# A change to a kernel

A Trainium2 kernel in Tile. Each change is traced through the code before it is run; then its result is given, and at the end why.

## The inputs

The reference program's inputs, by name, type and shape:

~~~text
x: float32 [4, 256, 256]
ctx_1024: float32 [4, 4096, 256]
mask_BxS2_bk0: bool [4, 4096]
L0_xattn_Wq_w: float32 [1024, 256]
L0_xattn_Wq_b: float32 [1024]
L0_xattn_out_w: float32 [256, 1024]
L0_xattn_out_b: float32 [256]
L0_attn_pos: float32 [511, 1, 256]
L0_attn_in_proj_weight: float32 [768, 256]
L0_attn_in_proj_bias: float32 [768]
L0_attn_pos_proj_weight: float32 [256, 256]
L0_attn_pos_proj_bias: float32 [256]
L0_attn_out_proj_weight: float32 [256, 256]
L0_attn_out_proj_bias: float32 [256]
L0_attn_r_w_bias: float32 [16, 16]
L0_attn_r_r_bias: float32 [16, 16]
L0_ffn_g_shared: float32 [256]
L0_ffn_W1_s: float32 [2, 256, 1024]
L0_ffn_b1_s: float32 [2, 1024]
L0_ffn_W2_s: float32 [2, 1024, 256]
L0_ffn_b2_s: float32 [2, 256]
L0_ffn_g_routed: float32 [256]
L0_ffn_W1_r: float32 [8, 256, 1024]
L0_ffn_b1_r: float32 [8, 1024]
L0_ffn_W2_r: float32 [8, 1024, 256]
L0_ffn_b2_r: float32 [8, 256]
L0_ffn_centroids: float32 [256, 8]
L1_xattn_Wq: float32 [256, 256]
L1_xattn_bq: float32 [256]
L1_xattn_Wkv: float32 [256, 512]
L1_xattn_bkv: float32 [512]
L1_xattn_Wo: float32 [256, 256]
L1_xattn_bo: float32 [256]
L1_attn_Wq: float32 [256, 256]
L1_attn_bq: float32 [256]
L1_attn_Wk: float32 [256, 256]
L1_attn_bk: float32 [256]
L1_attn_Wv: float32 [256, 256]
L1_attn_bv: float32 [256]
L1_attn_Wo: float32 [256, 256]
L1_attn_bo: float32 [256]
L1_attn_W1: float32 [256, 1024]
L1_attn_b1: float32 [1024]
L1_attn_W2: float32 [1024, 256]
L1_attn_b2: float32 [256]
L1_attn_g1: float32 [256]
L1_attn_beta1: float32 [256]
L1_attn_g2: float32 [256]
L1_attn_beta2: float32 [256]
L1_ffn_Wq: float32 [256, 256]
L1_ffn_bq: float32 [256]
L1_ffn_Wk: float32 [256, 256]
L1_ffn_bk: float32 [256]
L1_ffn_Wv: float32 [256, 256]
L1_ffn_bv: float32 [256]
L1_ffn_Wo: float32 [256, 256]
L1_ffn_bo: float32 [256]
L1_ffn_g1: float32 [256]
L1_ffn_be1: float32 [256]
L1_ffn_g2: float32 [256]
L1_ffn_be2: float32 [256]
L1_ffn_Wg: float32 [256, 8]
L1_ffn_bg: float32 [8]
L1_ffn_We: float32 [8, 256, 256]
L1_ffn_bexp: float32 [8, 256]
~~~

## The kernel

This version passes the check below. Parts that the changes do not touch are left out, as marked.

~~~python
from contextlib import ExitStack
import numpy as np
import concourse.bacc as bacc
import concourse.bass as bass
import concourse.tile as tile
from concourse import mybir
from concourse.bass_utils import run_bass_kernel_spmd
from concourse.masks import make_identity
F32 = mybir.dt.float32
U8 = mybir.dt.uint8
AF = mybir.ActivationFunctionType
ALU = mybir.AluOpType
AX = mybir.AxisListType
P = 128
B = 4
S = 256
NT = B * S
TT = NT // P
D = 256
DC = D // P
NK = 4096
H = 16
HD = D // H
G = 4
SLAB = 512
NS = NK // SLAB
KC = NK // P
FF = 1024
FC = FF // P
NE = 8
SLOT_TILES = (2 * NT + NE * (P - 1)) // P
EPS = 1e-5
EPS_RMS = float(np.finfo(np.float32).eps)
MASKED = -1e30
UNITS = 4
UNIT_MASK = (HD, 0)
UNIT_MAX = (HD + 1, 1)
VW = HD + 1
# ... lines 39 to 56 left out
COL_AT, N_COLS = _at(COLS)
ROW_AT, N_ROWS = _at(ROWS)
CONST_AT, N_CONSTS = _at(CONSTS)
class Net:
# ... lines 61 to 66 left out
        self.small = pool("small", 2)
        self.act = None
        self.n = 0
        self.turn = 0
        self.ident = self.const.tile([P, P], F32, name="ident")
        make_identity(nc, self.ident)
        self.cols = self.const.tile([P, N_COLS], F32, name="cols")
# ... lines 74 to 76 left out
        self.ones = self.const.tile([1, P], F32, name="ones")
# ... lines 78 to 80 left out
    def block(self, ctx, name, sc=(2, 2), mm=3):
        psum = bass.MemoryType.PSUM
        new = lambda n, bufs, **kw: ctx.enter_context(
            self.tc.tile_pool(name=f"{name}_{n}", bufs=bufs, reuse_waits="tile", **kw)
        )
        self.ps_sc = new("ps_sc", sc[0], space=psum)
        self.sc_banks = sc[1]
        self.ps_mm = new("ps_mm", mm, space=psum)
        self.ps_o = new("ps_o", 1, space=psum)
        self.act = new("sb", 1)
        return self.act
    def col(self, name, i=0):
        at = COL_AT[name].start + i
        return self.cols[:, at : at + 1]
    def row(self, name):
        at = ROW_AT[name]
        n = at.stop - at.start
        return self.load(self.act, name, [1, n], self.a["rows"][:, at])
    def konst(self, name):
        return self.consts[:, CONST_AT[name]]
    def name(self, what):
        self.n += 1
        return f"{what}_{self.n}"
    def mm_tile(self, what="mm"):
        return self.ps_mm.tile([P, 512], F32, tag="mm", name=self.name(what))
    def sc_tile(self, what="sc"):
        return self.ps_sc.tile([P, self.sc_banks, 512], F32, tag="sc", name=self.name(what))
    def load(self, pool, name, shape, src, tag=None, bufs=None):
# ... lines 109 to 111 left out
    def load_w(self, pool, name, tag=None, bufs=None):
        src = self.a[name]
        k, n = src.shape
        return self.load(pool, name, [P, k // P, n], src.rearrange("(k p) n -> p k n", p=P), tag, bufs)
    def evacuate(self, dst, src, bias=None):
        self.turn ^= 1
        if self.turn:
            if bias is None:
                self.nc.vector.tensor_copy(dst, src)
            else:
                self.nc.vector.tensor_scalar(dst, src, bias, None, ALU.add)
        elif bias is None:
            self.nc.scalar.copy(dst, src)
        else:
            self.nc.scalar.activation(dst, src, AF.Identity, bias=bias)
    def contract(self, out, pairs, bias=None):
        nc = self.nc
        if bias is not None:
            pairs = [*pairs, (self.ones[:, : out.shape[0]], bias)]
        for i, (w, m) in enumerate(pairs):
            nc.tensor.matmul(out, w, m, start=i == 0, stop=i == len(pairs) - 1)
    def rsqrt(self, v, eps):
        nc = self.nc
        n = v.shape[1]
        tiles = [self.small.tile([P, n], F32, tag=f"rs{i}", name=self.name(f"rs{i}")) for i in range(4)]
        ve, s, r, t = tiles
# ... lines 138 to 146 left out
    def normed(self, x, out, tiles=range(TT)):
        nc = self.nc
        n = len(tiles)
        stats = self.small.tile([P, n, 6], F32, tag="bn", name=self.name("bn"))
        mv = self.small.tile([P, n, 2], F32, tag="mv", name=self.name("mv"))
        for k, i in enumerate(tiles):
            nc.vector.bn_stats(stats[:, k, :], x[:, i, :])
            nc.vector.bn_aggr(mv[:, k, :], stats[:, k, :])
        rstd = self.rsqrt(mv[:, :, 1], EPS)
        for k, i in enumerate(tiles):
            nc.vector.tensor_scalar(
                out[:, i, :], x[:, i, :], mv[:, k, 0:1], rstd[:, k : k + 1], ALU.subtract, ALU.mult
            )
        return out
    def tokens(self, what, pool=None, bufs=None):
        return (pool or self.act).tile([P, TT, D], F32, tag=what, name=self.name(what), bufs=bufs)
    def transposed(self, src, what, scale=None, shift=None, pool=None):
        nc = self.nc
        out = (pool or self.act).tile([P, DC, NT], F32, tag=what, name=self.name(what))
        for q in range(TT // 4):
            for c in range(DC):
                ps = self.mm_tile("tr")
                for k in range(4):
                    nc.tensor.transpose(
                        ps[:, k * P : (k + 1) * P], src[:, 4 * q + k, c * P : (c + 1) * P], self.ident
                    )
                dst = out[:, c, q * 512 : (q + 1) * 512]
                if scale is None:
                    self.evacuate(dst, ps)
                elif shift is None:
                    nc.vector.tensor_scalar(dst, ps, self.col(scale, c), None, ALU.mult)
                else:
                    nc.vector.tensor_scalar(dst, ps, self.col(scale, c), self.col(shift, c), ALU.mult, ALU.add)
# ... lines 180 to 199 stand in the diff
    def halves(self, dsts, ps, bias, m, scalar_only=False):
        nc = self.nc
        for half, dst in enumerate(dsts):
            b, own = self.col(bias, 2 * m + half), self.col("half", half)
            if half and not scalar_only:
# ... lines 205 to 217 stand in the diff
        self.contract(ps[0:1, :D], [*pairs, (self.ones[:, :1], self.row(bias))])
        row = self.act.tile([1, D], F32, tag="ob", name=self.name("ob"))
        self.nc.scalar.copy(row, ps[0:1, :D])
        return row
    def negated_maxima(self, pool):
        out = []
        for half in range(2):
            out.append(pool.tile([P, S // P, P], F32, tag=f"negm{half}", name=self.name("negm")))
            self.nc.gpsimd.memset(out[half], 0.0)
        return out
    def turned(self, ps, src):
        for t in range(S // P):
            self.nc.tensor.transpose(ps[:, t * P : (t + 1) * P], src[:, t, :], self.ident)
        return ps[:, :S]
    def sums(self, pool, acc, o):
        nc = self.nc
        ps = acc[:, S : S + 4 * (S // P)]
        for t in range(S // P):
            nc.tensor.matmul(
                ps[:, 4 * t : 4 * t + 4], o[:, t * P : (t + 1) * P], self.konst("pick"), start=True, stop=True
            )
        rec = pool.tile([P, S // P, 4], F32, tag="rec", name=self.name("rec"), bufs=2)
        nc.vector.reciprocal(rec, ps.rearrange("p (t j) -> p t j", j=4))
        wide = pool.tile([P, S // P, P], F32, tag="wide", name=self.name("wide"), bufs=2)
        nc.gpsimd.tensor_copy(
# ... lines 243 to 321 stand in the diff
        into(first + i, ps[:, :D])
    def l0_xattn(self, x):
        nc, a = self.nc, self.a
        with ExitStack() as ctx:
            pool = self.block(ctx, "x0")
            wq = self.load_w(pool, "x0_wqT")
            xn = self.normed(x, self.tokens("xn"))
            xT = self.transposed(xn, "xT")
            qT = pool.tile([P, 8, NT], F32, name="x0_qT")
            for p in range(8):
                for n in range(2):
                    ps = self.mm_tile("q")
                    cols = slice(n * 512, (n + 1) * 512)
                    self.contract(ps, [(wq[:, k, p * P : (p + 1) * P], xT[:, k, cols]) for k in range(DC)])
                    self.evacuate(qT[:, p, cols], ps, self.col("x0_qb", p))
            wo = self.load_w(pool, "x0_woT")
            x_out = x
            brow = self.load(pool, "x0_qb", [1, 1024], a["x0_qb"])
            ob = self.row("x0_ob")
            for b in range(B):
                prod = self.sc_tile("gram")
                for n in range(4):
                    t = pool.tile([P, 8, D + 1], F32, tag="ctx", name=self.name("ctx"), bufs=3)
# ... lines 345 to 366 left out
                sums = pool.tile([1, 2, 1024], F32, tag="sums", name=self.name("sums"), bufs=2)
# ... lines 368 to 418 left out
    def l0_attn(self, x):
        nc, a = self.nc, self.a
        with ExitStack() as ctx:
# ... lines 422 to 431 left out
            NR = 2 * B - 1
# ... lines 433 to 462 left out
                ps = self.mm_tile("bd")
# ... lines 464 to 515 left out
        mul, add = ALU.mult, ALU.add
        n = [0]
        def new(shape, dtype=F32, into=pool):
            n[0] += 1
            return into.tile(shape, dtype, name=self.name(f"place{n[0]}"))
        by_expert = lambda t: t.unsqueeze(1).to_broadcast([P, TT, NE])
        flat = chosen.rearrange("p t e -> p (t e)")
        ps = self.mm_tile("rank")
        nc.tensor.matmul(ps[:, : TT * NE], self.konst("below"), flat, start=True, stop=True)
        nc.tensor.matmul(ps[:, TT * NE : 2 * TT * NE], self.all_ones, flat, start=True, stop=True)
        sums = ps[:, : 2 * TT * NE].rearrange("p (a t e) -> p a t e", a=2, e=NE)
# ... lines 527 to 532 left out
        step = new([P, NE, NE])
# ... lines 534 to 537 left out
        tiles, base, end = new([P, NE]), new([P, NE]), new([P, NE])
# ... lines 539 to 545 left out
        nc.vector.scalar_tensor_tensor(pos, by_expert(base), float(P), pos, op0=mul, op1=add)
        slots = new([P, 2, TT], mybir.dt.uint32, into=kept)
        shares = new([P, 2, TT], into=kept)
        wide = lambda t: t.unsqueeze(2).to_broadcast([P, TT, NE])
        for side, (shift, pick) in enumerate(((-2.0 * SLOT_TILES * P, ALU.min), (1.0, ALU.max))):
# ... lines 551 to 561 left out
            past, self.konst("tiles").unsqueeze(2).to_broadcast(every), end.unsqueeze(1).to_broadcast(every), ALU.is_ge
# ... lines 563 to 567 left out
            past, expert.unsqueeze(2).to_broadcast(every), self.konst("tiles")[:, :NE].unsqueeze(1).to_broadcast(every),
# ... lines 569 to 571 left out
        where = new([P, SLOT_TILES], mybir.dt.int32, into=kept)
        nc.vector.tensor_copy(where, expert)
        each = [P, SLOT_TILES, FC, NE]
        part = pool.tile(each, F32, tag="h", name=self.name("part"), bufs=2)
        first = self.cols[:, COL_AT["f0_b1"]][:, : NE * FC].rearrange("p (e f) -> p f e", f=FC)
# ... lines 577 to 579 left out
        bias = new([P, SLOT_TILES, FC], into=kept)
        nc.vector.tensor_reduce(bias, part, AX.X, add)
        return slots, shares, where, bias
    def l0_ffn(self, x):
        nc, a = self.nc, self.a
        with ExitStack() as ctx:
# ... lines 586 to 600 left out
            with self.tc.tile_pool(name="f0_shared", bufs=1, reuse_waits="tile") as first:
# ... lines 602 to 621 left out
                total = self.small.tile([P, TT], F32, tag="total", name=self.name("total"))
# ... lines 623 to 645 left out
                    ps = self.mm_tile("gT")
                    nc.tensor.transpose(ps[: NE + 2, :P], gates[:, i, :], self.ident)
                    gT = self.small.tile([NE + 2, P], F32, tag="gT", name=self.name("gT"))
                    nc.scalar.copy(gT, ps[: NE + 2, :P])
                    ps = self.mm_tile("b2")
# ... lines 651 to 680 left out
            tiles = ctx.enter_context(self.tc.tile_pool(name="f0_tiles", bufs=1, reuse_waits="tile"))
# ... lines 682 to 684 left out
                src = tiles.tile([P, D], F32, tag="row", name=self.name("row"), bufs=4)
# ... lines 686 to 719 left out
                ps = self.mm_tile("ro")
# ... lines 721 to 749 left out
    def l1_xattn(self, x):
        nc, a = self.nc, self.a
        UN = B * UNITS
        STEPS = KC // 2
        ALL = UN * STEPS
        AHEAD = STEPS + 2
        HALF = NK // 2
        with ExitStack() as ctx:
# ... lines 758 to 769 left out
            with self.tc.tile_pool(name="x1_in", bufs=1, reuse_waits="tile") as first:
# ... lines 771 to 782 left out
            main = ctx.enter_context(self.tc.tile_pool(name="x1_main", bufs=1, reuse_waits="tile"))
# ... lines 784 to 857 left out
                qm[un] = main.tile([P, S], F32, tag="qm", name=self.name("qm"), bufs=2)
                nc.vector.tensor_add(qm[un], self.turned(self.mm_tile("nm"), negm[u % 2]), q[:, b, u, :])
            def into(i, ps):
                nc.vector.tensor_add(x[:, i, :], ps, x[:, i, :])
# ... lines 862 to 888 left out
                sc_bank, mm_bank = lambda: self.sc_tile()[:, 0, :], lambda: self.mm_tile("mx")
# ... lines 890 to 898 left out
                    probs[j] = main.tile([P, 512], F32, tag="probs", name=self.name("probs"), bufs=8)
# ... lines 900 to 902 left out
                        mx[un2] = main.tile([P, S // P, 4, NS], F32, tag="mx", name=self.name("mx"), bufs=2)
                    nc.vector.tensor_reduce(mx[un2][:, k2 % 2, j, k2 // 2 : k2 // 2 + 1], bd[j], AX.X, ALU.max)
            def weigh(t, probs, acc):
                un, k = divmod(t, STEPS)
                b, u = divmod(un, UNITS)
                for c in range(2):
                    chunk = 2 * k + c
                    for j in range(4):
                        at = (chunk % VC * H + 8 * (u // 2) + 4 * (u % 2) + j) * VW
                        nc.tensor.matmul(
# ... lines 913 to 917 left out
                            tile_position=(0, 32 * j),
                        )
            with self.tc.manual_schedule():
# ... lines 921 to 924 left out
                last = acc = rec = None
                for t in range(-AHEAD, ALL + 2):
                    probs, o = {}, None
                    on, ahead = 0 <= t < ALL, t + AHEAD < ALL
# ... lines 929 to 934 left out
                    if last:
                        if (t - 1) % STEPS == 0:
                            acc = self.ps_o.tile([P, 512], F32, tag="o", name=self.name("acc"))
                        weigh(t - 1, last, acc)
                        if t % STEPS == 0:
                            o = main.tile([P, S], F32, tag="osb", name=self.name("osb"), bufs=2)
                            nc.scalar.copy(o, acc[:, :S])
                    if on and ahead:
                        rows(t, (2, 3), (0, 1), probs)
                    fill(t)
                    un, k = divmod(t + AHEAD, STEPS)
                    if k == STEPS - 1 and un < UN:
                        close_maxima(un)
                    if k == 0 and 0 < un <= UN:
                        turn_maxima(un - 1)
                    if rec is not None:
                        b, u = divmod(rec[0], UNITS)
                        nc.vector.tensor_mul(q[:, b, u, :], rec[1], self.turned(self.mm_tile("rec"), rec[2]))
                        rec = None
                        if u == UNITS - 1:
                            for i in range(S // P):
                                self.project_out(q[:, b], wo, ob, i, into, 2 * b)
                    if o is not None:
# ... lines 958 to 1126 stand in the diff
        net = Net(ctx, tc, a, out)
        x = net.tokens("x", net.res)
        tiled = lambda ap: ap.rearrange("(t p) d -> p t d", p=P)
# ... lines 1130 to 1136 stand in the diff
    return out.reshape(H * 32, w.shape[1])
def _heads_col(b):
    out = np.zeros((H, 32), b.dtype)
    out[:, :HD] = b.reshape(H, HD)
    return out.reshape(G, P).T
def _pairs(w):
    return w.reshape(*w.shape[:-1], -1, 2)[..., ::-1].reshape(w.shape)
def _col(b):
    return b.reshape(-1, P).T
def _constants():
    out = np.zeros((P, N_CONSTS), np.float32)
    at = lambda name: out[:, CONST_AT[name]]
    p = np.arange(P)
    at("pick")[32 * np.arange(4) + HD, np.arange(4)] = 1.0
    at("heads")[p, p // HD] = 1.0
    e = np.arange(NE * NE)
    at("before")[:, e % NE < e // NE] = 1.0
    at("below")[:] = p[:, None] < p[None, :]
    at("bounds")[:] = P * np.arange(NE)
    at("tiles")[:] = np.arange(SLOT_TILES)
    return out
def _turns():
    turns = np.zeros((P, 2, 2, S), np.float32)
# ... lines 1160 to 1163 left out
    for half in range(2):
        for j in range(4):
            for i in range(HD):
                row = 32 * j + HD * half + i
# ... lines 1168 to 1173 left out
def _unit_col(b, one=None):
    out = np.zeros((UNITS, 4, 32), np.float32)
    for u in range(UNITS):
        low = HD * (u % 2)
# ... lines 1178 to 1188 left out
    cols = {
        "x0_qb": _col(i["L0_xattn_Wq_b"]),
        "a0_qb": _col(in_b[:D]), "a0_rr": _col(i["L0_attn_r_r_bias"]), "a0_pb": _col(i["L0_attn_pos_proj_bias"]),
        "f0_gs": _col(i["L0_ffn_g_shared"]), "f0_gr": _col(i["L0_ffn_g_routed"]),
        "f0_b1": _col(np.concatenate([i["L0_ffn_b1_r"], i["L0_ffn_b1_s"]])),
        "half": _halves(), "one": _unit_col(np.zeros(H * HD), UNIT_MAX)[:, :2],
# ... lines 1195 to 1204 left out
    rows = {
        "x0_ob": i["L0_xattn_out_b"], "a0_ob": i["L0_attn_out_proj_bias"],
        "x1_ob": i["L1_xattn_bo"], "a1_ob": i["L1_attn_bo"], "a1_b2": i["L1_attn_b2"],
        "f1_ob": i["L1_ffn_bo"], "f1_bg": i["L1_ffn_bg"],
    }
    row = lambda *parts: np.concatenate([p.reshape(-1) for p in parts])[None, :]
# ... lines 1211 to 1256 left out
~~~

## The check

Each version is built for the chip and then run in the instruction-level simulator with its race detector on. The run must end, and the outputs must be finite and agree with the reference within bounds. A version can fail by a data race, a semaphore race, a deadlock, NaN or inf, wrong values, a read of memory that it has not written, or a refusal by the build. The simulator fills memory that was never written with NaN and refuses most reads of bytes that still belong to an earlier tile. Tile gives a tile its slot at its first write; tiles of one tag take their slots in the order in which the code first writes them, while other ready work may be reordered; a deadlock over slots is found when the kernel is built. The race detector takes semaphore waits and drains, with what follows from them, as order. Queue order serves between TensorE's matmuls and transposes, except in the row-tile case below; on another engine it does not order a compute instruction's write after an earlier compute instruction's read, whatever the distance. It also counts as data races, when nothing orders them, two engines on one PSUM bank and 32-partition quadrant, reads included; two matmuls from different row tiles of one tiling mode into one bank and quadrant; and two Pool instructions in which different Q7 cores both read or both write the same 16 partitions, the cores being counted from each operand's start partition. A wait on an engine's compute instruction covers its earlier compute instructions. Most reads of SBUF or PSUM bytes last written under another tensor's name are refused, padding included.

## Change 1, to the kernel above

~~~diff
--- before.py
+++ after.py
@@ -180,20 +180,21 @@
         return out
     def top2(self, score, logit, pool=None):
         nc = self.nc
-        shape = [P, TT, NE, NE]
+        n = score.shape[1]
+        shape = [P, n, NE, NE]
         pool = pool or self.act
         more, same = (pool.tile(shape, F32, tag=f"top{i}", name=self.name(f"top{i}")) for i in range(2))
         other = lambda t: t.unsqueeze(2).to_broadcast(shape)
         own = lambda t: t.unsqueeze(3).to_broadcast(shape)
         flat = lambda t: t.rearrange("p t e j -> p t (e j)")
-        before = self.konst("before").unsqueeze(1).to_broadcast([P, TT, NE * NE])
+        before = self.konst("before").unsqueeze(1).to_broadcast([P, n, NE * NE])
         nc.vector.tensor_tensor(more, other(logit), own(logit), ALU.is_gt)
         nc.vector.tensor_tensor(same, other(score), own(score), ALU.is_equal)
-        step = pool.tile([P, TT, NE * NE], F32, tag="top2", name=self.name("top2"))
+        step = pool.tile([P, n, NE * NE], F32, tag="top2", name=self.name("top2"))
         nc.vector.tensor_tensor(step, before, flat(more), ALU.subtract)
         nc.vector.tensor_mul(step, step, flat(same))
         nc.vector.tensor_add(step, step, flat(more))
-        rank = self.small.tile([P, TT, NE], F32, tag="rank", name=self.name("rank"))
+        rank = pool.tile([P, n, NE], F32, tag="rank", name=self.name("rank"))
         nc.vector.tensor_reduce(rank, step.rearrange("p t (e j) -> p t e j", j=NE), AX.X, ALU.add)
         nc.vector.tensor_scalar(rank, rank, 2.0, None, ALU.is_lt)
         return rank
@@ -205,13 +206,6 @@
                 nc.vector.tensor_scalar(dst, ps, own, b, ALU.mult, ALU.add)
             else:
                 nc.scalar.activation(dst, ps, AF.Identity, bias=b, scale=own)
-    def project_heads(self, w, x, bias, out):
-        for n in range(x.shape[2] // 512):
-            cols = slice(n * 512, (n + 1) * 512)
-            for m in range(DC):
-                ps = self.mm_tile("ph")
-                self.contract(ps, [(w[:, k, m * P : (m + 1) * P], x[:, k, cols]) for k in range(DC)])
-                self.halves([out[:, 2 * m + h, cols] for h in range(2)], ps, bias, m)
     def output_row(self, w, value_bias, bias):
         ps = self.mm_tile("ob")
         pairs = [(self.col(value_bias, u), w[:, u, :]) for u in range(UNITS)]
@@ -243,79 +237,6 @@
             wide.rearrange("p t (j c) -> p t j c", c=32), rec.unsqueeze(3).to_broadcast([P, S // P, 4, 32])
         )
         return wide
-    def self_attention(self, pool, q, k, v, out, project):
-        nc = self.nc
-        UN = B * UNITS
-        negm = self.negated_maxima(pool)
-        qm, probs, accs, os, recs = {}, {}, {}, {}, {}
-        at = lambda un: (un % UNITS, slice(un // UNITS * S, (un // UNITS + 1) * S))
-        def quad(i, low):
-            heads = (0, 1) if low else (2, 3)
-            others = (2, 3) if low else (0, 1)
-            i2 = i + 2
-            sc = {j: self.sc_tile() for j in heads} if 0 <= i < UN else {}
-            bd = {j: self.mm_tile("mx") for j in others} if i2 < UN else {}
-            rows = lambda j: slice(32 * j, 32 * j + 32)
-            for c in range(2):
-                for j in sc:
-                    u, cols = at(i)
-                    key = slice(cols.start + c * P, cols.start + (c + 1) * P)
-                    nc.tensor.matmul(
-                        sc[j][:, 0, c * S : (c + 1) * S], k[rows(j), u, key], qm[i][rows(j), :], start=True, stop=True
-                    )
-                for j in bd:
-                    u, cols = at(i2)
-                    own = slice(cols.start + c * P, cols.start + (c + 1) * P)
-                    nc.tensor.matmul(
-                        bd[j][:, c * S : (c + 1) * S], q[rows(j), u, own], k[rows(j), u, cols], start=True, stop=True
-                    )
-            for j in sc:
-                probs[i, j] = pool.tile([P, 512], F32, tag="probs", name=self.name("probs"), bufs=8)
-                nc.scalar.activation(probs[i, j], sc[j][:, 0, :], AF.Exp, scale=0.25)
-            for j in bd:
-                nc.vector.tensor_reduce(
-                    negm[i2 % 2][:, :, 32 * j + UNIT_MAX[i2 % 2]],
-                    bd[j].rearrange("p (t s) -> p t s", s=S), AX.X, ALU.max, negate=True,
-                )
-        def weigh(i):
-            u, cols = at(i)
-            acc = accs[i] = self.ps_o.tile([P, 512], F32, tag="o", name=self.name("acc"))
-            for c in range(2):
-                for j in range(4):
-                    nc.tensor.matmul(
-                        acc[32 * j : 32 * j + 32, :S],
-                        v[:, cols.start // P + c, 4 * u + j, :],
-                        probs[i, j][:, c * S : (c + 1) * S],
-                        start=c == 0,
-                        stop=c == 1,
-                        tile_position=(0, 32 * j),
-                    )
-            os[i] = pool.tile([P, S], F32, tag="osb", name=self.name("osb"), bufs=3)
-            nc.scalar.copy(os[i], acc[:, :S])
-        with self.tc.manual_schedule():
-            for i in range(-2, UN + 6):
-                quad(i, True)
-                ps = self.ps_o.tile([P, 512], F32, tag="f", name=self.name("nm"))
-                if 0 <= i + 1 < UN:
-                    maxima = self.turned(ps, negm[(i + 1) % 2])
-                if 0 <= i - 3 < UN:
-                    u, cols = at(i - 3)
-                    shares = self.turned(ps[:, S:], recs[i - 3])
-                if 0 <= i + 1 < UN:
-                    u, cols = at(i + 1)
-                    qm[i + 1] = pool.tile([P, S], F32, tag="qm", name=self.name("qm"), bufs=2)
-                    nc.vector.tensor_add(qm[i + 1], maxima, q[:, u, cols])
-                if 0 <= i - 3 < UN:
-                    u, cols = at(i - 3)
-                    nc.vector.tensor_mul(out[:, u, cols], os[i - 3], shares)
-                if 0 <= i - 2 < UN:
-                    recs[i - 2] = self.sums(pool, accs[i - 2], os[i - 2])
-                b, r = divmod(i - 7, UNITS)
-                if 0 <= b < B and r < 2:
-                    project(2 * b + r)
-                quad(i, False)
-                if 0 <= i - 1 < UN:
-                    weigh(i - 1)
     def project_out(self, ctx, w, row, i, into, first=0):
         ps = self.mm_tile("po")
         self.contract(ps[:, :D], [(ctx[:, u, i * P : (i + 1) * P], w[:, u, :]) for u in range(UNITS)], row)
@@ -958,169 +879,352 @@
                         rec = (t // STEPS - 1, o, self.sums(main, acc, o))
                     last = probs
         return x
-    def values_of_tokens(self, pool, w, xT):
-        nc = self.nc
-        v = pool.tile([P, TT, H, 32], F32, tag="sv", name=self.name("sv"))
-        nc.gpsimd.memset(v[:, :, :, HD:], 0.0)
-        nc.gpsimd.memset(v[:, :, :, HD : HD + 1], 1.0)
-        for i in range(TT):
-            ps = self.mm_tile("sv")
-            self.contract(ps[:, :D], [(xT[:, k, i * P : (i + 1) * P], w[:, k, :]) for k in range(DC)])
-            self.evacuate(v[:, i, :, :HD], ps[:, :D].rearrange("p (h d) -> p h d", d=HD))
-        return v
-    def l1_attn(self, x):
+    def l1_self(self, x, out):
         nc, a = self.nc, self.a
+        NB = S // P
         with ExitStack() as ctx:
-            pool = self.block(ctx, "a1", sc=(3, 1))
-            names = ("a1_wq", "a1_wqs", "a1_wk", "a1_wks", "a1_wv", "a1_wo", "a1_W1", "a1_W2")
-            wq, wqs, wk, wks, wv, wo, w1, w2 = (self.load_w(pool, n) for n in names)
+            pool = self.block(ctx, "l1", sc=(3, 1))
+            def tile(tag, shape, bufs):
+                return pool.tile(shape, F32, tag=tag, name=self.name(tag), bufs=bufs)
+            names = ("a1_wq", "a1_wqs", "a1_wk", "a1_wks", "a1_wv")
+            wq1, wqs1, wk1, wks1, wv1 = (self.load_w(pool, n) for n in names)
             turns = self.load(pool, "turns", [P, 2, 2, S], a["turns"].rearrange("p (h t s) -> p h t s", h=2, t=2))
-            ob = self.output_row(wo, "a1_bv", "a1_ob")
-            z = self.normed(x, self.tokens("xn"))
-            zn = self.normed(z, self.tokens("zn", pool))
-            zT = self.transposed(zn, "xT", "a1_g1", "a1_be1")
-            v = self.values_of_tokens(pool, wv, zT)
-            def rotated(w, ws, bias, biass, what, one=None):
-                out = pool.tile([P, UNITS, NT], F32, name=what)
-                for n in range(2):
-                    cols = slice(n * 512, (n + 1) * 512)
-                    for m in range(DC):
-                        parts = []
-                        for weight in (w, ws):
-                            ps = self.mm_tile("ro")
-                            self.contract(
-                                ps, [(weight[:, k, m * P : (m + 1) * P], zT[:, k, cols]) for k in range(DC)]
-                            )
-                            parts.append(ps)
-                        for half in range(2):
-                            u = 2 * m + half
-                            ts = []
-                            for turn, (ps, b) in enumerate(zip(parts, (bias, biass))):
-                                t = pool.tile([P, 2, S], F32, tag=f"ro{turn}", name=self.name("ro"), bufs=2)
-                                nc.vector.scalar_tensor_tensor(
-                                    t,
-                                    ps.rearrange("p (b s) -> p b s", s=S),
-                                    self.col(b, u),
-                                    turns[:, half, turn].unsqueeze(1).to_broadcast([P, 2, S]),
-                                    op0=ALU.add,
-                                    op1=ALU.mult,
-                                )
-                                ts.append(t.rearrange("p b s -> p (b s)"))
-                            if one:
-                                nc.gpsimd.tensor_scalar(ts[1], ts[1], self.col(one, half), None, ALU.add)
-                            nc.gpsimd.tensor_add(out[:, u, cols], *ts)
-                return out
-            q = rotated(wq, wqs, "a1_bq", "a1_bqs", "a1_q")
-            k = rotated(wk, wks, "a1_bk", "a1_bks", "a1_k", "one")
-            att = pool.tile([P, UNITS, NT], F32, name="a1_att")
-            y = self.tokens("y", pool)
-            x_out = x
-            def into(i, ps):
-                nc.vector.tensor_add(y[:, i, :], ps, z[:, i, :])
-                nc.gpsimd.tensor_add(x_out[:, i, :], y[:, i, :], x[:, i, :])
-            self.self_attention(pool, q, k, v, att, lambda i: self.project_out(att, wo, ob, i, into))
-            yn = self.normed(y, self.tokens("zn", pool))
-            yT = self.transposed(yn, "xT", "a1_g2", "a1_be2")
-            b2 = self.row("a1_b2")
-            for n in range(2):
-                cols = slice(n * 512, (n + 1) * 512)
-                h = pool.tile([P, FC, 512], F32, tag="sv", name=self.name("h1"))
-                for f in range(FC):
-                    ps = self.mm_tile("h1")
-                    self.contract(ps, [(w1[:, c, f * P : (f + 1) * P], yT[:, c, cols]) for c in range(DC)])
-                    nc.scalar.activation(h[:, f, :], ps, AF.Relu, bias=self.col("a1_b1", f))
-                for t in range(4):
-                    i = 4 * n + t
-                    ps = self.mm_tile("h2")
-                    self.contract(
-                        ps[:, :D], [(h[:, f, t * P : (t + 1) * P], w2[:, f, :]) for f in range(FC)], b2
-                    )
-                    nc.vector.tensor_add(x_out[:, i, :], ps[:, :D], x_out[:, i, :])
-        return x_out
-    def l1_ffn(self, x):
-        nc, a = self.nc, self.a
-        with ExitStack() as ctx:
-            pool = self.block(ctx, "f1", sc=(3, 1))
-            wq, wk, wv, wo, wg = (self.load_w(pool, n) for n in ("f1_wq", "f1_wk", "f1_wv", "f1_wo", "f1_wg"))
+            wo1, w1, w2 = (self.load_w(pool, n) for n in ("a1_wo", "a1_W1", "a1_W2"))
+            ob1, b2 = self.output_row(wo1, "a1_bv", "a1_ob"), self.row("a1_b2")
+            wq2, wk2, wv2, wo2, wg = (self.load_w(pool, n) for n in ("f1_wq", "f1_wk", "f1_wv", "f1_wo", "f1_wg"))
+            ob2, bg = self.output_row(wo2, "f1_bv", "f1_ob"), self.row("f1_bg")
             we = pool.tile([P, DC, NE, D], F32, name="f1_we")
             for c in range(DC):
                 nc.sync.dma_start(we[:, c], a["f1_we"][:, c * P : (c + 1) * P, :].rearrange("e p n -> p e n"))
             be = self.load(pool, "f1_bexp", [NE, D], a["f1_bexp"])
             affine = pool.tile([P, 4, D], F32, name="f1_affine")
             nc.sync.dma_start(affine.rearrange("p a d -> p (a d)"), a["f1_affine"].partition_broadcast(P))
-            z = self.normed(x, self.tokens("xn"))
-            zT = self.transposed(z, "xT")
-            ob = self.output_row(wo, "f1_bv", "f1_ob")
-            q = pool.tile([P, UNITS, NT], F32, name="f1_q")
-            k = pool.tile([P, UNITS, NT], F32, name="f1_k")
-            self.project_heads(wq, zT, "f1_bq", q)
-            self.project_heads(wk, zT, "f1_bk", k)
-            v = self.values_of_tokens(pool, wv, zT)
-            att = pool.tile([P, UNITS, NT], F32, name="f1_att")
-            o = self.tokens("o", pool)
-            into = lambda i, ps: nc.scalar.copy(o[:, i, :], ps)
-            self.self_attention(pool, q, k, v, att, lambda i: self.project_out(att, wo, ob, i, into))
-            def affine_norm(src, n, residual, out):
-                self.normed(src, src)
-                for i in range(TT):
-                    nc.gpsimd.tensor_mul(src[:, i, :], src[:, i, :], affine[:, n, :])
-                    nc.vector.tensor_add(src[:, i, :], src[:, i, :], affine[:, n + 1, :])
-                    nc.gpsimd.tensor_add(out[:, i, :], src[:, i, :], residual[:, i, :])
-            y = self.tokens("y", pool)
-            affine_norm(o, 0, z, y)
-            yT = self.transposed(y, "xT")
-            prob = pool.tile([P, TT, NE], F32, name="f1_prob")
-            bg = self.row("f1_bg")
-            ps = self.mm_tile("gl")
-            for i in range(TT):
-                self.contract(
-                    ps[:, i * NE : (i + 1) * NE],
-                    [(yT[:, c, i * P : (i + 1) * P], wg[:, c, :]) for c in range(DC)],
-                    bg,
-                )
-            logits = pool.tile([P, TT, NE], F32, name="f1_logits")
-            nc.vector.tensor_copy(logits, ps[:, : TT * NE].rearrange("p (t e) -> p t e", e=NE))
-            m = self.small.tile([P, TT], F32, tag="total", name=self.name("gm"))
-            wide = lambda t: t.unsqueeze(2).to_broadcast([P, TT, NE])
-            nc.vector.tensor_reduce(m, logits, AX.X, ALU.max)
-            nc.vector.tensor_tensor(prob, logits, wide(m), ALU.subtract)
-            nc.scalar.activation(prob, prob, AF.Exp)
-            nc.vector.tensor_reduce(m, prob, AX.X, ALU.add)
-            nc.vector.reciprocal(m, m)
-            nc.vector.tensor_mul(prob, prob, wide(m))
-            gates = self.top2(prob, logits)
-            nc.vector.tensor_mul(gates, gates, prob)
-            moe = self.tokens("o", pool)
-            for i in range(TT):
+            negm = self.negated_maxima(pool)
+            own = lambda b: x[:, NB * b : NB * (b + 1), :]
+            q, k, v, att, zs, ys = {}, {}, {}, {}, {}, {}
+            def inverse_root(var, eps=EPS):
+                shape = [P, var.shape[1]]
+                new = lambda i: pool.tile(shape, F32, tag=f"ir{i}", name=self.name(f"ir{i}"), bufs=3)
+                ve, s, r, t = (new(i) for i in range(4))
+                nc.vector.tensor_scalar(ve, var, eps, None, ALU.add)
+                nc.scalar.activation(s, ve, AF.Ln)
+                nc.scalar.activation(r, s, AF.Exp, scale=-0.5)
+                nc.vector.tensor_mul(t, r, r)
+                nc.vector.tensor_mul(t, t, ve)
+                nc.vector.tensor_scalar(t, t, -0.5, 1.5, ALU.mult, ALU.add)
+                nc.vector.tensor_mul(r, r, t)
+                return r
+            def moments(src):
+                stats = pool.tile([P, NB, 6], F32, tag="st", name=self.name("st"), bufs=3)
+                mv = pool.tile([P, NB, 2], F32, tag="mo", name=self.name("mo"), bufs=3)
+                for t in range(NB):
+                    nc.vector.bn_stats(stats[:, t, :], src[:, t, :])
+                    nc.vector.bn_aggr(mv[:, t, :], stats[:, t, :])
+                return mv, inverse_root(mv[:, :, 1])
+            def apply(src, mv, r, dst):
+                for t in range(NB):
+                    nc.vector.tensor_scalar(
+                        dst[:, t, :], src[:, t, :], mv[:, t, 0:1], r[:, t : t + 1], ALU.subtract, ALU.mult
+                    )
+            def turn(src, scale=None, shift=None):
+                ps = self.mm_tile("tr")
+                for c in range(DC):
+                    for t in range(NB):
+                        at = c * S + t * P
+                        nc.tensor.transpose(ps[:, at : at + P], src[:, t, c * P : (c + 1) * P], self.ident)
+                dst = tile("T", [P, DC, S], 4)
+                if scale is None:
+                    nc.scalar.copy(dst.rearrange("p c s -> p (c s)"), ps)
+                else:
+                    for c in range(DC):
+                        nc.scalar.activation(
+                            dst[:, c, :], ps[:, c * S : (c + 1) * S], AF.Identity,
+                            bias=self.col(shift, c), scale=self.col(scale, c),
+                        )
+                return dst
+            def values(key, w, xT):
+                v[key] = t = tile("v", [P, NB, H, 32], 3)
+                nc.gpsimd.memset(t[:, :, :, HD:], 0.0)
+                nc.gpsimd.memset(t[:, :, :, HD : HD + 1], 1.0)
+                ps = self.mm_tile("v")
+                for i in range(NB):
+                    self.contract(ps[:, i * D : (i + 1) * D], [(xT[:, c, i * P : (i + 1) * P], w[:, c, :]) for c in range(DC)])
+                nc.scalar.copy(t[:, :, :, :HD], ps.rearrange("p (i h d) -> p i h d", i=NB, d=HD))
+            def heads(w, xT, m, ps):
+                self.contract(ps, [(w[:, c, m * P : (m + 1) * P], xT[:, c, :]) for c in range(DC)])
+            def rotated(dst, ws, biases, xT, m, one):
+                ps = self.mm_tile("ro")
+                for i, w in enumerate(ws):
+                    heads(w, xT, m, ps[:, i * S : (i + 1) * S])
+                for half in range(2):
+                    u = 2 * m + half
+                    ts = []
+                    for i, bias in enumerate(biases):
+                        t = tile(f"ro{i}", [P, S], 2)
+                        nc.vector.scalar_tensor_tensor(
+                            t, ps[:, i * S : (i + 1) * S], self.col(bias, u), turns[:, half, i], op0=ALU.add, op1=ALU.mult
+                        )
+                        ts.append(t)
+                    if one:
+                        nc.gpsimd.tensor_scalar(ts[1], ts[1], self.col("one", half), None, ALU.add)
+                    nc.gpsimd.tensor_add(dst[:, u, :], *ts)
+            def projected(key, wo, row):
+                ps = self.mm_tile("po")
+                for t in range(NB):
+                    pairs = [(att[key][:, u, t * P : (t + 1) * P], wo[:, u, :]) for u in range(UNITS)]
+                    self.contract(ps[:, t * D : (t + 1) * D], pairs, row)
+                return ps
+            flat = lambda t: t.rearrange("p t d -> p (t d)")
+            def before_first(b):
+                z = zs[0, b] = tile("z", [P, NB, D], 5)
+                mv, r = moments(own(b))
+                apply(own(b), mv, r, z)
+                vz = pool.tile([P, NB], F32, tag="vz", name=self.name("vz"), bufs=3)
+                nc.vector.tensor_mul(vz, r, r)
+                nc.vector.tensor_mul(vz, vz, mv[:, :, 1])
+                r2 = inverse_root(vz)
+                zn = tile("n", [P, NB, D], 4)
+                for t in range(NB):
+                    nc.scalar.activation(zn[:, t, :], z[:, t, :], AF.Copy, scale=r2[:, t : t + 1])
+                yield 0.0, 9.0
+                zT = turn(zn, "a1_g1", "a1_be1")
+                yield 0.5, 1.5
+                q[0, b], k[0, b] = (tile(n, [P, UNITS, S], 3) for n in "qk")
+                for m in range(DC):
+                    rotated(q[0, b], (wq1, wqs1), ("a1_bq", "a1_bqs"), zT, m, False)
+                    yield 1.8, 0.0
+                    rotated(k[0, b], (wk1, wks1), ("a1_bk", "a1_bks"), zT, m, True)
+                    yield 1.8, 0.0
+                values((0, b), wv1, zT)
+                yield 1.8, 4.0
+            def after_first(b):
+                ps = projected((0, b), wo1, ob1)
+                y = tile("y", [P, NB, D], 2)
+                nc.vector.tensor_add(flat(y), ps, flat(zs.pop((0, b))))
+                nc.gpsimd.tensor_add(flat(own(b)), flat(y), flat(own(b)))
+                mv, r = moments(y)
+                yn = tile("n", [P, NB, D], 4)
+                apply(y, mv, r, yn)
+                yield 4.4, 7.0
+                yT = turn(yn, "a1_g2", "a1_be2")
+                yield 0.5, 1.5
+                h = tile("h", [P, FC, S], 1)
+                for f in range(0, FC, 2):
+                    ps = self.mm_tile("h1")
+                    for i in range(2):
+                        part = ps[:, i * S : (i + 1) * S]
+                        self.contract(part, [(w1[:, c, (f + i) * P : (f + i + 1) * P], yT[:, c, :]) for c in range(DC)])
+                        nc.scalar.activation(h[:, f + i, :], part, AF.Relu, bias=self.col("a1_b1", f + i))
+                    yield 1.8, 0.0 if f + 2 < FC else 1.0
+                ps = self.mm_tile("h2")
+                for t in range(NB):
+                    self.contract(
+                        ps[:, t * D : (t + 1) * D], [(h[:, f, t * P : (t + 1) * P], w2[:, f, :]) for f in range(FC)], b2
+                    )
+                    if t + 1 < NB:
+                        yield 3.9, 0.0
+                nc.vector.tensor_add(flat(own(b)), ps, flat(own(b)))
+                z = zs[1, b] = tile("z", [P, NB, D], 5)
+                mv, r = moments(own(b))
+                apply(own(b), mv, r, z)
+                yield 3.9, 6.0
+                zT = turn(z)
+                yield 0.5, 1.5
+                q[1, b], k[1, b] = (tile(n, [P, UNITS, S], 3) for n in "qk")
+                for w, bias, dst in ((wq2, "f1_bq", q[1, b]), (wk2, "f1_bk", k[1, b])):
+                    ps = self.mm_tile("ph")
+                    for m in range(DC):
+                        heads(w, zT, m, ps[:, m * S : (m + 1) * S])
+                        self.halves([dst[:, 2 * m + i, :] for i in range(2)], ps[:, m * S : (m + 1) * S], bias, m)
+                    yield 1.8, 0.0
+                values((1, b), wv2, zT)
+                yield 1.8, 2.0
+            def after_second(b):
+                ps = projected((1, b), wo2, ob2)
+                o = tile("n", [P, NB, D], 4)
+                nc.scalar.copy(flat(o), ps)
+                both = lambda n: affine[:, n, :].unsqueeze(1).to_broadcast([P, NB, D])
+                def affine_norm(src, n, residual, dst):
+                    mv, r = moments(src)
+                    nc.gpsimd.tensor_tensor(residual, residual, both(n + 1), ALU.add)
+                    apply(src, mv, r, src)
+                    nc.vector.tensor_tensor(src, src, both(n), ALU.mult)
+                    nc.gpsimd.tensor_tensor(dst, src, residual, ALU.add)
+                y = tile("y", [P, NB, D], 2)
+                affine_norm(o, 0, zs.pop((1, b)), y)
+                yield 4.4, 9.0
+                yT = turn(y)
+                nc.gpsimd.tensor_tensor(own(b), own(b), y, ALU.add)
+                yield 0.5, 1.5
+                ps = self.mm_tile("gl")
+                for t in range(NB):
+                    self.contract(
+                        ps[:, t * NE : (t + 1) * NE], [(yT[:, c, t * P : (t + 1) * P], wg[:, c, :]) for c in range(DC)], bg
+                    )
+                small = lambda what, shape: tile(what, shape, 2)
+                logits, prob, m = small("gl", [P, NB, NE]), small("gp", [P, NB, NE]), small("gm", [P, NB])
+                nc.vector.tensor_copy(logits, ps[:, : NB * NE].rearrange("p (t e) -> p t e", e=NE))
+                wide = lambda t: t.unsqueeze(2).to_broadcast([P, NB, NE])
+                nc.vector.tensor_reduce(m, logits, AX.X, ALU.max)
+                nc.vector.tensor_tensor(prob, logits, wide(m), ALU.subtract)
+                nc.scalar.activation(prob, prob, AF.Exp)
+                nc.vector.tensor_reduce(m, prob, AX.X, ALU.add)
+                nc.vector.reciprocal(m, m)
+                nc.vector.tensor_mul(prob, prob, wide(m))
+                gates = small("gg", [P, NB, NE])
+                nc.vector.tensor_mul(gates, self.top2(prob, logits), prob)
+                yield 1.3, 6.0
                 ps = self.mm_tile("gT")
-                nc.tensor.transpose(ps[:NE, :P], gates[:, i, :], self.ident)
-                gT = self.small.tile([NE, P], F32, tag="gT", name=self.name("gT"))
-                nc.scalar.copy(gT, ps[:NE, :P])
+                for t in range(NB):
+                    nc.tensor.transpose(ps[:NE, t * P : (t + 1) * P], gates[:, t, :], self.ident)
+                gT = pool.tile([NE, S], F32, tag="gT2", name=self.name("gT"), bufs=1)
+                nc.scalar.copy(gT, ps[:NE, :S])
+                yield 0.5, 1.0
+                moe, other = (tile(n, [P, NB, D], 2) for n in ("moe", "moe2"))
                 ps = self.mm_tile("be")
-                nc.tensor.matmul(ps[:, :D], gT, be, start=True, stop=True)
-                nc.scalar.copy(moe[:, i, :], ps[:, :D])
-                for e2 in range(NE // 4):
-                    sc = [self.mm_tile("we") for n in range(2)]
-                    for n in range(2):
-                        e = 4 * e2 + 2 * n
+                for t in range(NB):
+                    nc.tensor.matmul(ps[:, t * D : (t + 1) * D], gT[:, t * P : (t + 1) * P], be, start=True, stop=True)
+                nc.scalar.copy(flat(moe), ps)
+                yield 1.0, 0.0
+                for e in range(0, NE, 2):
+                    for t in range(NB):
+                        ps = self.mm_tile("we")
                         self.contract(
-                            sc[n],
+                            ps,
                             [
-                                (yT[:, c, i * P : (i + 1) * P], we[:, c, e : e + 2, :].rearrange("p e n -> p (e n)"))
+                                (yT[:, c, t * P : (t + 1) * P], we[:, c, e : e + 2, :].rearrange("p e n -> p (e n)"))
                                 for c in range(DC)
                             ],
                         )
-                    for n in range(4):
-                        e = 4 * e2 + n
                         nc.vector.scalar_tensor_tensor(
-                            moe[:, i, :], sc[n // 2][:, (n % 2) * D : (n % 2 + 1) * D], gates[:, i, e : e + 1],
-                            moe[:, i, :], op0=ALU.mult, op1=ALU.add,
+                            moe[:, t, :], ps[:, :D], gates[:, t, e : e + 1], moe[:, t, :], op0=ALU.mult, op1=ALU.add
                         )
-                nc.gpsimd.tensor_add(y[:, i, :], y[:, i, :], x[:, i, :])
-            x_out = x
-            affine_norm(moe, 2, y, x_out)
-        return x_out
-BLOCKS = ["l0_xattn", "l0_attn", "l0_ffn", "l1_xattn", "l1_attn", "l1_ffn"]
+                        gate = gates[:, t, e + 1 : e + 2]
+                        if e == 0:
+                            nc.scalar.activation(other[:, t, :], ps[:, D:], AF.Copy, scale=gate)
+                        else:
+                            part = tile("part", [P, D], 2)
+                            nc.scalar.activation(part, ps[:, D:], AF.Copy, scale=gate)
+                            nc.gpsimd.tensor_add(other[:, t, :], other[:, t, :], part)
+                        yield 1.8, 0.0
+                nc.vector.tensor_add(flat(moe), flat(moe), flat(other))
+                affine_norm(moe, 2, own(b), own(b))
+                nc.sync.dma_start(out[:, NB * b : NB * (b + 1), :], own(b))
+                yield 0.0, 0.0
+            now, tasks = [0.0], []
+            def begin(work, key):
+                tasks.append([work, now[0], key])
+            def piece(task):
+                try:
+                    cost, lag = next(task[0])
+                    now[0] += cost
+                    task[1] = now[0] + lag
+                except StopIteration:
+                    tasks.remove(task)
+                    return False
+                return True
+            def between(time):
+                end = now[0] + time
+                while now[0] < end:
+                    ready = [t for t in tasks[:3] if t[1] <= now[0]]
+                    if not ready:
+                        break
+                    piece(ready[0])
+            def through(key):
+                while any(t[2] == key for t in tasks):
+                    at = next(i for i, t in enumerate(tasks) if t[2] == key)
+                    ready = [t for t in tasks[: at + 1] if t[1] <= now[0]]
+                    if ready:
+                        piece(ready[0])
+                    else:
+                        now[0] = min(t[1] for t in tasks[: at + 1])
+            UN = 2 * B * UNITS
+            where = lambda i: ((i // (B * UNITS), i // UNITS % B), i % UNITS)
+            qm, probs, accs, os, recs = {}, {}, {}, {}, {}
+            def quad(i, low):
+                on = (0, 1) if low else (2, 3)
+                others = (2, 3) if low else (0, 1)
+                i2 = i + 2
+                sc = {j: self.sc_tile()[:, 0, :] for j in on} if 0 <= i < UN else {}
+                bd = {j: self.mm_tile("mx") for j in others} if i2 < UN else {}
+                rows = lambda j: slice(32 * j, 32 * j + 32)
+                for c in range(NB):
+                    for j in sc:
+                        key, u = where(i)
+                        nc.tensor.matmul(
+                            sc[j][:, c * S : (c + 1) * S], k[key][rows(j), u, c * P : (c + 1) * P], qm[i][rows(j), :],
+                            start=True, stop=True,
+                        )
+                    for j in bd:
+                        key, u = where(i2)
+                        nc.tensor.matmul(
+                            bd[j][:, c * S : (c + 1) * S], q[key][rows(j), u, c * P : (c + 1) * P], k[key][rows(j), u, :],
+                            start=True, stop=True,
+                        )
+                for j in sc:
+                    probs[i, j] = tile("probs", [P, 512], 8)
+                    nc.scalar.activation(probs[i, j], sc[j], AF.Exp, scale=0.25)
+                for j in bd:
+                    nc.vector.tensor_reduce(
+                        negm[i2 % 2][:, :, 32 * j + UNIT_MAX[i2 % 2]],
+                        bd[j].rearrange("p (t s) -> p t s", s=S), AX.X, ALU.max, negate=True,
+                    )
+                now[0] += 1.07
+            def weigh(i):
+                key, u = where(i)
+                acc = accs[i] = self.ps_o.tile([P, 512], F32, tag="o", name=self.name("acc"))
+                for c in range(NB):
+                    for j in range(4):
+                        nc.tensor.matmul(
+                            acc[32 * j : 32 * j + 32, :S],
+                            v[key][:, c, 4 * u + j, :],
+                            probs.pop((i, j)) [:, c * S : (c + 1) * S] if c == NB - 1 else probs[i, j][:, c * S : (c + 1) * S],
+                            start=c == 0,
+                            stop=c == NB - 1,
+                            tile_position=(0, 32 * j),
+                        )
+                os[i] = tile("osb", [P, S], 3)
+                nc.scalar.copy(os[i], acc[:, :S])
+                now[0] += 1.0
+            with self.tc.manual_schedule():
+                for b in range(B):
+                    begin(before_first(b), ("first", b))
+                through(("first", 0))
+                for i in range(-2, UN + 4):
+                    if i + 2 < UN:
+                        (side, b), u = where(i + 2)
+                        if u == 0:
+                            through(("first", b) if side == 0 else ("mid", b))
+                    quad(i, True)
+                    ps = self.ps_o.tile([P, 512], F32, tag="f", name=self.name("nm"))
+                    if 0 <= i + 1 < UN:
+                        maxima = self.turned(ps, negm[(i + 1) % 2])
+                    if 0 <= i - 3 < UN:
+                        shares = self.turned(ps[:, S:], recs.pop(i - 3))
+                    if 0 <= i + 1 < UN:
+                        key, u = where(i + 1)
+                        qm[i + 1] = tile("qm", [P, S], 2)
+                        nc.vector.tensor_add(qm[i + 1], maxima, q[key][:, u, :])
+                    if 0 <= i - 3 < UN:
+                        key, u = where(i - 3)
+                        if u == 0:
+                            att[key] = tile("att", [P, UNITS, S], 2)
+                        nc.vector.tensor_mul(att[key][:, u, :], os.pop(i - 3), shares)
+                    if 0 <= i - 2 < UN:
+                        recs[i - 2] = self.sums(pool, accs.pop(i - 2), os[i - 2])
+                    now[0] += 1.0
+                    if 0 <= i - 3 < UN:
+                        (side, b), u = where(i - 3)
+                        if u == UNITS - 1:
+                            begin(after_first(b) if side == 0 else after_second(b), ("mid" if side == 0 else "last", b))
+                            tasks[-1][1] += 1.0
+                    between(7.0)
+                    quad(i, False)
+                    if 0 <= i - 1 < UN:
+                        weigh(i - 1)
+                while tasks:
+                    through(tasks[0][2])
+BLOCKS = ["l0_xattn", "l0_attn", "l0_ffn", "l1_xattn"]
 def build(tc, a, out):
     nc = tc.nc
     with ExitStack() as ctx:
@@ -1130,7 +1234,7 @@
         nc.sync.dma_start(x, tiled(a["x"]))
         for block in BLOCKS:
             x = getattr(net, block)(x)
-        nc.sync.dma_start(tiled(out), x)
+        net.l1_self(x, tiled(out))
 def _heads_rows(w):
     out = np.zeros((H, 32, w.shape[1]), w.dtype)
     out[:, :HD] = w.reshape(H, HD, w.shape[1])
~~~

### Trace

1. Hunks in order.
 - `top2`: the tile count becomes `n = score.shape[1]`, and `rank` moves from `self.small` into `pool`.
 - `project_heads` and `self_attention` are removed. `output_row` stays as it was and is only context.
 - `values_of_tokens`, `l1_attn` and `l1_ffn` give way to `l1_self`: one block pool (`sc=(3, 1)`, mm 3), new tags q, k, v, T, z, n, y, h, att, moe, and generators interleaved with attention under `manual_schedule`.
 - `BLOCKS` drops two names, and `build` calls `net.l1_self(x, tiled(out))`, which stores each batch itself.

2. `top2`. For 8 tiles the shapes match the old ones. For `l1_self`, `n` is 2: `more` is [128, 2, 8, 8] and `step` is [128, 2, 64]. `rank` is consumed by `nc.vector.tensor_mul(gates, self.top2(prob, logits), prob)` in the same piece. Nothing is left open by this hunk.

3. Timeline of the generators, since it decides the slots of q, k and v (3 each). `through(("first", 0))` ends at 24.0. At i=-2 tasks 1 to 3 do their norms and become ready at 35.07. At i=1 all three turn. At i=2 `through(("first", 1))` writes q, k and v of batch 1 and ends at 52.06; `between` then runs four pieces of batch 2, to 61.33. At i=3 `between` runs from 65.47 to 72.47: values of batch 2 (67.27), then batch 3's q m=0 (69.07), k m=0 (70.87) and q m=1 (72.67).

4. Is k[0,3], the fourth `"k"` tile, stuck? It wants the slot of k[0,0], which `quad(3, False)` still reads, after it in code order. The GpSimd add waits, and VectorE then waits on a `ro` slot. TensorE needs two `mx` slots and two `sc` slots: q m=1 holds one of three mm slots, the other two were read by VectorE before it blocked, and ScalarE is not blocked. So `quad(3, False)` can issue, k[0,0] is released, and GpSimd goes on. On per-engine order this is a stall and not a cycle.

5. The same question for v[0,3] at i=4. Its memset waits for v[0,0], read last by `weigh(3)` at the end of i=4, and ScalarE's copy into v waits for the same slot. Before `weigh(3)` come two `sc` tiles, whose slots are freed by exps of `quad(4, True)` already issued, and two `mx` tiles, with one mm slot held by the values. `probs` of unit 3 are complete. `weigh(3)` can issue, so this also resolves.

6. Middle and last trips. h (1 buffer): batch 0 writes it at i=10 and reads it at i=11; batch 1 writes it at i=14, batch 2 at i=18, batch 3 at i=22. att (2): att[0,2] is first written at i=11, after `projected((0, 0), ...)` at i=7; att[1,0] at i=19, after att[0,2] was projected at i=16. z (5): four of side 0, and (1,0) arrives after (0,0) is consumed. k[1,3] at i=25 takes k[1,0], last read at i=19. gT2 (1): batch 0 uses it at i=27 and 28, batch 1 at i=32 and 33, batches 2 and 3 in the tail, one after the other. None of these holds a cycle.

7. The set-up tiles are next. `new("sb", 1)` gives `self.act` one buffer per tag. `output_row` makes its result with `row = self.act.tile([1, D], F32, tag="ob", name=self.name("ob"))`: a fixed tag, no `bufs`. The removed `l1_attn` and `l1_ffn` each called it once, in separate pools. `l1_self` calls it twice in one pool:
 `ob1, b2 = self.output_row(wo1, "a1_bv", "a1_ob"), self.row("a1_b2")`
 `ob2, bg = self.output_row(wo2, "f1_bv", "f1_ob"), self.row("f1_bg")`
 Do both rows then live in one slot?

8. The readers. `ob1` is read by `ps = projected((0, b), wo1, ob1)` in `after_first(b)`, for b=0 at i=7 and for b=3 at i=20. `ob2` is read from `after_second(0)` at i=24. The first write of `ob2` is `self.nc.scalar.copy(row, ps[0:1, :D])`, issued during set-up, before `with self.tc.manual_schedule():`. One slot under tag `"ob"` means this copy must wait until `ob1` is released, which depends on TensorE matmuls at i=20.

9. Can those matmuls run while the copy waits? ScalarE takes its instructions in order, a strict FIFO by the Trainium skill's page on PSUM. With the copy at its written place, ScalarE blocks before `nc.scalar.activation(s, ve, AF.Ln)` of `before_first(0)`. Without that, `zn`, `zT`, q and k of batch 0 never exist, no attention unit runs, `att` is never written, and `projected` never reads `ob1`. The cycle is: copy of `ob2`, release of `ob1`, `projected((0, 3))`, every exp and copy on ScalarE, copy of `ob2`.

10. Would reordering save it? Other ready work may pass a blocked instruction, and a copy delayed to between i=20 and i=24 would break the cycle on paper. The copy stands before the region of `manual_schedule`, though, and the work that would have to pass it stands inside that region, whose point is that the written order is kept. The printed lines offer no way for a set-up copy to slide twenty trips into it. The builder's treatment of that boundary is not shown, so some doubt remains. The slots of step 4 and step 5 differ: there the blocked engine is not the one that the release needs.

11. Remaining places. `self.row("a1_b2")` and `self.row("f1_bg")` pass different names to `load`, whose lines are left out. `"half"` and `"one"` are columns in `cols`. GpSimd reads only SBUF tiles, such as `ts`, `other`, `part` and `residual`. The store `nc.sync.dma_start(out[:, NB * b : NB * (b + 1), :], own(b))` follows the last write of that slice and covers two token tiles per batch, four times. The interior of `probs.pop((i, j))` runs only on the last c, after the c=0 read.

12. Space. The pool comes to about 191 KiB: weights and set-up tiles near 69, z, n, T, q, k and v 62, h, att, y, moe, probs and the rest near 60. With x at 8 KiB, and the const and small pools whose lines are partly left out, the total approaches 208 KiB; it cannot be formed in bytes, so no refusal can be shown.

13. Weighing: the forecast is a deadlock over the single `"ob"` slot, found when the kernel is built. `ob2` cannot be written until `ob1` has been read at i=20, and that read needs ScalarE past the blocked copy. It stands ahead of the close but unproved space total and of the stalls on k and v, which resolve.

Verdict before the run: it deadlocks (chance of passing: 7 in 100).

### Result

The version deadlocked.

~~~text
DeadlockException: Deadlock detected!
Tile ob_4196_16822 (needed by I-16823, InstTensorCopy from kernel.py::214) is waiting for a slot of tag 'ob' of pool 'l1_sb' (bufs=1); all of that tag's slots are held by ob_4187_16800.
Tile k_4404_17467 (needed by I-17493, InstTensorTensor from kernel.py::970) is waiting for a slot of tag 'k' of pool 'l1_sb' (bufs=3); all of that tag's slots are held by k_4217_16885, k_4327_17226, k_4361_17330.
Tile ro0_4416_17505 (needed by I-17506, InstTensorScalarPtr from kernel.py::964) is waiting for a slot of tag 'ro0' of pool 'l1_sb' (bufs=2); all of that tag's slots are held by ro0_4411_17488, ro0_4413_17494.
Tile mx_4423_17518 (needed by I-17522, InstMatmult from kernel.py::1160) is waiting for a slot of tag 'mm' of pool 'l1_ps_mm' (bufs=3); all of that tag's slots are held by mx_4422_17517, ob_4194_16814, ro_4415_17500.
If the tiles on a line above must be live at the same time, raise bufs= for their tag or give some of them another tag.
  line 1357, in kernel: with tile.TileContext(nc) as tc:
~~~

## Trying a fix

Steps 7 to 9 found it: `ob_4196_16822` is `ob2`, whose copy at line 214 waits for `ob_4187_16800`, which is `ob1`. PSUM tile `ob_4194_16814` therefore stays held, so `mx_4423_17518` gets no `mm` slot. Each row needs its own SBUF slot in `l1_sb`.

~~~diff
--- before.py
+++ after.py
@@ -211,5 +211,5 @@
         pairs = [(self.col(value_bias, u), w[:, u, :]) for u in range(UNITS)]
         self.contract(ps[0:1, :D], [*pairs, (self.ones[:, :1], self.row(bias))])
-        row = self.act.tile([1, D], F32, tag="ob", name=self.name("ob"))
+        row = self.act.tile([1, D], F32, tag=f"ob_{bias}", name=self.name("ob"))
         self.nc.scalar.copy(row, ps[0:1, :D])
         return row
~~~

The tags `ob_a1_ob` and `ob_f1_ob` let both rows live together, so the set-up copy runs and its PSUM tile is released. At i=3 the three `mm` slots then hold `ro_4415_17500` and both `mx` tiles, and `quad(3, False)` can release the first `k`. The new slot adds 1 KiB to a pool whose total is close to the limit but not countable. A later stall on `v` or `att` could also show, though the order of the engines speaks against it. Chance of passing: 82 in 100.

The patched version was refused by the build.

~~~text
ValueError: Not enough space for pool "l1_sb" with 194.90625 kb per partition, max_allocated=0 in MemoryType.SB. There was 194.0625 kb per partition left
  Pool allocated at kernel.py:83
  line 1358, in kernel: build(tc, a, out)
  line 1230, in build: with ExitStack() as ctx:
~~~

### A second try, on top of the first

The run no longer reports the deadlock over `ob_4196_16822`, but stops at space, so it does not yet show whether the rest of the schedule runs. The first patch fell short by its own cost. `l1_sb` now needs 194.90625 KiB with 194.0625 KiB left. The added tag holds a [1, 256] F32 row, 1 KiB per partition, so the pool had needed 193.90625 KiB and had fitted. At least 0.84375 KiB must be saved while both result rows stay live. `output_row` keeps two rows per call: the bias that `self.row(bias)` loads, read only by its own matmul, and the result copied from PSUM. The copy comes after that matmul, so it can write into the loaded row. That removes both `ob` tiles, 2 KiB, and cuts no buffers that the interleaving uses.

~~~diff
--- before.py
+++ after.py
@@ -210,6 +210,6 @@
         ps = self.mm_tile("ob")
         pairs = [(self.col(value_bias, u), w[:, u, :]) for u in range(UNITS)]
-        self.contract(ps[0:1, :D], [*pairs, (self.ones[:, :1], self.row(bias))])
-        row = self.act.tile([1, D], F32, tag=f"ob_{bias}", name=self.name("ob"))
+        row = self.row(bias)
+        self.contract(ps[0:1, :D], [*pairs, (self.ones[:, :1], row)])
         self.nc.scalar.copy(row, ps[0:1, :D])
         return row
~~~

`l1_sb` falls to 192.90625 KiB, 1.15625 KiB below what is left. The names `a1_ob` and `f1_ob` likely give `load` separate slots, as the other loads in this pool need. The copy overwrites a row whose only earlier reader is the matmul it already depends on, so Tile orders it. `l1_xattn` likely uses the same helper and gains space too. The main risk is a later stall or race in the interleaved schedule that neither run has reached. Chance of passing: 82 in 100.

The patched version passed the check.

The run confirms that the `l1_sb` pool fits and the schedule completes without the deadlock; the patched version was not run on a chip. The patch cures the fault and gives up none of the interleaving. That `load` gives the two rows separate slots was a guess at left-out lines. "Steps 7 to 9 found it" credits one step too many: step 9 closes the cycle through a blocked ScalarE, while the message shows later ScalarE work going ahead.

## Why change 1 failed

The deciding rule, stated by the deadlock message, is that a tile gets a slot only when its tag has a free one. The first row of tag `"ob"` stays held until `projected((0, 3), wo1, ob1)`, so the copy that makes `ob2` cannot go. That copy is also the only reader of its PSUM tile, which keeps one `mm` slot.

At i=3 the `ro` tile keeps another. It waits for a `ro0` slot, hence for the GpSimd add into the fourth `k` tile, hence for the last read of the first, in `quad(3, False)`. That quad lacks its second `mx` slot, so TensorE never reaches the read of `ob1`.

Before the change `l1_attn` and `l1_ffn` each called `output_row` once, in separate pools. The first try's refusal has a plainer rule: a pool's tags must fit together in what its partition has left.

On a chip. The build stops while the instructions are being ordered, so no program exists and nothing reaches a chip.

The trace in hindsight. Steps 7 and 8 decided it: one `"ob"` slot, two rows, the first read late. The road from there was partly wrong.

Step 9 is false: "ScalarE blocks before `nc.scalar.activation(s, ve, AF.Ln)`". The message shows three `k` tiles already holding slots, so that work passed the copy. Step 10's "no way for a set-up copy to slide" was a guess; work inside `manual_schedule` as far as i=3 went ahead of it. Its remark that a copy delayed to between i=20 and i=24 would break the cycle is false too: while the copy waits, its PSUM tile keeps an `mm` slot, and TensorE stops at i=3.

Step 4 is false for this version: "this is a stall and not a cycle". It counted three `mm` slots where only two were free of the set-up tile. Step 5 makes the same count, so its "this also resolves" does not hold for this version, which stops before i=4. Step 13 repeats both errors: that the read needs ScalarE past the copy, and that the stalls on k and v resolve.

Step 12's space doubt is closed by the first try's refusal. With its extra 1 KiB row the pool needed 194.90625 KiB against 194.0625, so the failing version's pool, at 193.90625, fits by 0.15625 KiB. Step 12's "about 191 KiB" was nearly 3 KiB low.

To carry over. When work from two pools is merged into one, check every helper that allocates under a fixed tag with one buffer for being called twice while its first tile is still needed. Count also the PSUM tile that the blocked evacuation keeps, and the space that another slot would take.
